# A change to a kernel

A Trainium2 kernel in raw Bass. Each change is traced through the code before it is run; then its result is given, and at the end why.

## The inputs

From the reference program:

~~~python
kernel_name = 'mk_cond_seq_d2_seqx_r2_331cf4'
~~~

The reference program's inputs, by name, type and shape:

~~~text
x: float32 [4, 1024, 512]
cond_1024: float32 [4, 512]
L0_cond_ln_g: float32 [512]
L0_cond_ln_b: float32 [512]
L0_cond_Wg: float32 [512, 512]
L0_cond_bg: float32 [512]
L0_cond_Wb: float32 [512, 512]
L0_cond_bb: float32 [512]
L0_cond_Wqkv: float32 [1536, 512]
L0_cond_bqkv: float32 [1536]
L0_cond_Wp: float32 [512, 512]
L0_cond_bp: float32 [512]
L0_cond_W1: float32 [2048, 512]
L0_cond_b1: float32 [2048]
L0_cond_W2: float32 [512, 2048]
L0_cond_b2: float32 [512]
L1_cond_g1: float32 [512]
L1_cond_w_ada1: float32 [1024, 512]
L1_cond_b_ada1: float32 [1024]
L1_cond_w_qkv: float32 [1536, 512]
L1_cond_b_qkv: float32 [1536]
L1_cond_w_proj: float32 [512, 512]
L1_cond_b_proj: float32 [512]
L1_cond_g2: float32 [512]
L1_cond_w_ada2: float32 [1024, 512]
L1_cond_b_ada2: float32 [1024]
L1_cond_w_fc1: float32 [2048, 512]
L1_cond_b_fc1: float32 [2048]
L1_cond_w_fc2: float32 [512, 2048]
L1_cond_b_fc2: float32 [512]
~~~

## The kernel

This version passes the check below. Parts that the changes do not touch are left out, as marked.

~~~python
from contextlib import ExitStack
from itertools import islice
import concourse.bass as bass
from concourse import mybir
FP32, BF16, F32R = mybir.dt.float32, mybir.dt.bfloat16, mybir.dt.float32r
ALU = mybir.AluOpType
ACT = mybir.ActivationFunctionType
AX = mybir.AxisListType
P = 128
B, T, D = 4, 1024, 512
H, HD = 16, 32
FF = 2048
TT = T // P
KC = D // P
FC = FF // P
HALF = 512
# ... lines 17 to 29 left out
W_AT = {name: i for i, (name, _, _) in enumerate(TERNARY)}
STREAMS = [("ada1", "ada2"), ("qkv", "proj"), ("fc1",), ("fc2",)]
SHAPES = {"ada1": (2, 2 * D), "ada2": (2, 2 * D), "qkv": (KC, D), "proj": (KC, D), "fc1": (KC, D), "fc2": (KC, D)}
PIECES = [[(W_AT[name], a, c, *SHAPES[name]) for name in names for _, k, n in [TERNARY[W_AT[name]]]
           for a in range(0, k, SHAPES[name][0]) for c in range(0, n, SHAPES[name][1])] for names in STREAMS]
PIECE = 4 * D
VECTORS = [("ln_g", KC), ("ln_b", KC), ("bg", KC), ("bb", KC), ("g1", KC), ("g2", KC), ("b_ada1", 2 * KC), ("b_ada2", 2 * KC)]
ROW = {name: sum(n for _, n in VECTORS[:i]) for i, (name, _) in enumerate(VECTORS)}
ROWS = sum(n for _, n in VECTORS)
class Chain:
    def __init__(self, eng, sem, start=0, total=None):
        self.eng, self.sem, self.start, self.total, self.n = eng, sem, start, total, 0
    def mark(self, ins):
        self.n += 1
        return ins.then_inc(self.sem, 1)
    def wait(self):
        self.eng.wait_ge(self.sem, self.start + self.n)
    def wait_alone(self):
        self.wait()
# ... lines 49 to 71 left out
def prepare(nc, ins, mods, wq, dws):
    Pending.mods, Pending.wq, Pending.dws = mods, wq, dws
    Pending.xq = nc.dram_tensor("xq1", [B, P, TT, D], BF16).ap()
# ... lines 75 to 77 left out
class Attention:
# ... lines 79 to 101 left out
    def __init__(self, nc, ctx, sems, name, scale, out_scale, ident, stage, staged, values, tok, ps, prior=None):
        sb = lambda n, s, d: ctx.enter_context(nc.sbuf_tensor(name + n, s, d))
        sem = lambda n: sems.new(name + n)
        self.nc, self.scale, self.out_scale, self.ident = nc, scale, out_scale, ident
# ... lines 106 to 139 left out
    def buffers(self, nc, sb):
# ... lines 141 to 146 left out
        self.ones = sb("unit", [P, HD], FP32)
# ... lines 148 to 155 left out
    def setup_pool(self, pool):
        ch = Chain(pool, self.s_set)
        def fill(ap, value):
            ch.mark(pool.memset(ap, value))
            ch.wait()
# ... lines 161 to 164 left out
        for u, sums in enumerate((3 * HD, 0)):
            for r in range(0, P, HD):
                if r != sums:
                    ch.mark(pool.affine_select(out=self.fold[:, u, 0:HD], in_=self.fold[:, u, 0:HD], compare_op=ALU.not_equal,
                                               fill=1.0, base=-r, pattern=[[-1, HD]], channel_multiplier=1))
                    ch.wait()
# ... lines 171 to 202 left out
    def first_loads(self, sp, b, some=range(3)):
        for j in some:
            self.load(sp, b, H * b + j, 0, j)
    def run_sp(self, sp, b, late, after, extra=None, ready=None):
        if ready:
            ready()
        def head(i, k, N, ok, steps):
            if ok(k + 3):
                self.load(sp, b, N + 3, i + (k + 3) // NJ, (k + 3) % NJ)
            elif ok(k + 2):
                for j in range(NJ):
                    sp.wait_ge(self.s_load[j], self.LD * NQ * (b + 1))
                late()
# ... lines 216 to 263 left out
    def m_transpose(self, pe, N, u):
        pe.wait_ge(self.s_mlo, N + 1)
        pe.transpose(self.mt_ps[u], self.mh[:, :].bitcast(FP32), self.ident).then_inc(self.s_mt, 1)
# ... lines 267 to 275 left out
    def values_round(self, pe, E, r):
# ... lines 277 to 281 left out
        used = [j for j, n in enumerate(self.SUM_USED) if n == r]
        pe.wait_ge(self.s_exp, CHUNKS * E + max(TT * half + kt for half, kt in self.VALUES[r] if kt != self.SUM) + 1 + self.EXP_CREDIT)
        pe.wait_ge(self.s_sum, 2 * self.PER_HALF * E + used[-1] + 1)
        for c, (half, kt) in enumerate(self.VALUES[r]):
# ... lines 286 to 289 left out
            mm = pe.matmul(self.ot[half % 2][HD * c:HD * (c + 1), :], weights, tile, start=r == rounds[0], stop=r == rounds[-1])
        mm.then_inc(self.s_pv, 1)
    def out_transpose(self, pe, U, u):
        pe.wait_ge(self.s_ots, U + 1 + 1)
        for t in range(4):
            for c in range(P // HD):
                mm = pe.matmul(self.ot[u][HD * c:HD * (c + 1), t * (HD + 1):(t + 1) * (HD + 1)],
                               self.ots[:, u, t * P + HD * c:t * P + HD * (c + 1)], self.fold[:, u, :], start=True, stop=True)
        mm.then_inc(self.s_otr, 1)
# ... lines 299 to 351 left out
    def warm(self, act, b):
        act.wait_ge(self.s_one, b)
        act.activation(self.one[:, :], self.ident[:, 0:1], ACT.Exp).then_inc(self.s_one, 1)
# ... lines 355 to 419 left out
def layer0(nc, ins, mod, x_in, x_out, ss1, ident, ps):
    ctx, sems = ExitStack(), Semaphores(nc)
    with ctx:
        sb = lambda n, s, d: ctx.enter_context(nc.sbuf_tensor("a_" + n, s, d))
        sem = lambda n: sems.new("a_" + n)
# ... lines 425 to 428 left out
        def kept(name, shape, other, wanted):
            at = -(-nc.sbuf_base // 32) * 32
            return keep.enter_context(nc.sbuf_tensor(name, shape, FP32)), nc.alloc_sbuf_tensor_at("a_" + other, wanted, F32R, offset=at)
# ... lines 432 to 435 left out
        stage = Pending.stage = [keep.enter_context(nc.sbuf_tensor(n, [P, KC, T], F32R)) for n in ("qh", "ql", "kh", "kl")]
        s_hi, s_lo = sem("hi"), sem("lo")
        att = Pending.att = Attention(nc, keep, sems, "a_", 1.0, float(D) ** -0.5, ident, stage, (s_hi, s_lo), xv, tok, ps)
# ... lines 439 to 444 left out
        mod_p = sb("mod_p", [P, 2 * B * KC], FP32)
        mod_e = sb("mod_e", [P, 4 * B * KC], FP32)
        mod_t = sb("mod_t", [4 * B * KC, P], FP32)
        cT = sb("cT", [P, KC, B], FP32)
        cqT = sb("cqT", [P, KC, B], BF16)
        cam = sb("cam", [B, 1 + B], FP32)
        cs = sb("cs", [P, 6, B], FP32)
        vT = sb("vT", [P, ROWS], FP32)
        emb = sb("emb", [P, 2, 2 * KC, B], FP32)
        unit = sb("all_one", [P, P], FP32)
        r1 = sb("r1", [P, 2, TT], FP32)
        am1 = sb("am1", [P, 5, TT], FP32)
        dq_t = mod_t[0:TT, :]
        part = sb("part", [P, len(PIECES), max(len(g) for g in PIECES)], FP32)
        inv = sb("inv", [P, len(TERNARY)], FP32)
        late = [t[:, :, :].bitcast(FP32).rearrange("p k t -> p (k t)") for t in stage]
        wp = late[0][:, 0:KC * D].rearrange("p (k n) -> p k n", k=KC)
        mod_r = late[0][:, KC * D:(KC + 2) * D].rearrange("p (i d) -> p i d", i=2)
        bp = late[0][:, (KC + 2) * D:(KC + 3) * D]
        oT = late[1].rearrange("p (k t) -> p k t", k=KC)
        h1 = late[2].rearrange("p (t d) -> p t d", t=TT)
        xn = late[3].rearrange("p (t d) -> p t d", t=TT)
# ... lines 467 to 472 stand in the diff
        rs = [sb(f"rs{i}", [P, TT], FP32) for i in range(2)]
        nm = sb("nm", [P, TT], FP32)
        st1 = sb("st1", [P, TT, 6], FP32)
        s_w, s_late = sem("w_in"), sem("late_in")
        s_x, s_res = sem("x_in"), sem("res_in")
# ... lines 478 to 482 left out
        s_nm = sem("nm")
        s_ghi, s_glo, s_ones = sem("w_hi"), sem("w_lo"), sem("ones")
        s_gin, s_gout = [sem(f"w_hi_in{g}") for g in range(5)], [sem(f"w_hi_out{g}") for g in range(5)]
        s_qk, s_next = sem("qk"), sem("next_in")
        s_vp, s_val = sem("vp"), sem("val")
# ... lines 488 to 493 stand in the diff
        s_vw, s_clip, s_tern, s_wout = (sem(n) for n in ("v_weights", "clip", "tern", "wout"))
        s_emb, s_ve, s_mode, s_mte, s_rowse = (sem(n) for n in ("emb", "v_emb", "mod_e", "mod_e_t", "rows_e"))
        s_g1_in, s_sd2, s_v1, s_n1, s_n2 = (sem(n) for n in ("g1_in", "sd2", "v_next", "n1", "n2"))
        s_sc1, s_rnd1, s_q1, s_dq, s_qout = (sem(n) for n in ("sc1", "rnd1", "q1", "dq", "q1_out"))
        s_dqt, s_dqrow = sem("dq_t_ps"), sem("dq_row_ok")
        UN = 2 * KC
        mods, wq, dws = Pending.mods, Pending.wq, Pending.dws
# ... lines 501 to 521 left out
        OUTS = 16 * (TT + 2)
        SUM_AT = ((4, 5, 6, 7), (None, None, 3, 4), (None, None, 3, 4), (None, None, 3, 4))
        ROUND_AT = ((10, 11, 12, 13),) + ((8, 9, 17, 18),) * 3
        TERN_AT = ((11, 12, 13, 14),) + ((10, 12, 19, 21),) * 3
        TOT_AT, INV_AT = (8, 6, 6, 6), (9, 6, 6, 6)
        EMB_AT, MODE_AT, MTE_AT, ROWSE_AT = 15, 16, 17, 18
        total = lambda i: ps[:, 7, 448 + i:449 + i]
# ... lines 529 to 536 stand in the diff
        table = lambda t, i: t.rearrange("p (b i k) -> p i k b", b=B, i=2)[:, i, :, :]
        mod_col = lambda b, i, k: mod_p[:, 2 * KC * b + KC * i + k:2 * KC * b + KC * i + k + 1]
        UNITS = [(m, c) for q in range(KC) for c in range(2) for m in (q, KC + q)]
        BANKS = (0, 1, 2, 6)
        bank = lambda v: BANKS[v % len(BANKS)]
        PRE = 8
        MT = 20
        HALVES = [(c, k) for c in range(2) for k in range(KC)]
        def batches(eng, front, batch):
            front(0)
            for b in range(B):
                batch(b, b == B - 1)
        with nc.Block() as block:
            @block.sync
            def _(sp):
                def front(b):
                    sp.dma_start(xn, x_in[bass.ds(b * T, T), :].rearrange("(t p) d -> p t d", p=P)).then_inc(s_x, 16)
                def weights(b, some):
                    for j in some:
                        i, a, c, k, n = PIECES[b][j]
                        sp.dma_start(piece(b, j).rearrange("p (k n) -> p k n", k=k),
                                     ins["w_" + TERNARY[i][0]][a * P:(a + k) * P, c:c + n].rearrange("(k p) n -> p k n", p=P)).then_inc(s_wl, 16)
                def store_hi(g):
                    for i in range(2) if g == KC else (g,):
                        sp.wait_ge(s_ghi, (KC if g == KC else 0) + i + 1)
                        sp.dma_start(Pending.w_hi[:, (KC if g == KC else 0) + i, :], HOMES[i].bitcast(FP32)).then_inc(s_gout[g], 16)
                def load_hi(g):
                    for i in range(2) if g == KC else (g,):
# ... lines 565 to 577 stand in the diff
                    weights(0, range(4))
                    sp.wait_ge(s_rows0, 1)
                    sp.dma_start(mod.rearrange("b i (k p) -> (b i k) p", p=P), mod_t[0:2 * B * KC, :]).then_inc(s_mout, 16)
                def quantized(b):
                    if b < B - 1:
                        sp.wait_ge(s_wout, 16 * (2 + done(b + 1) - done(1) + 2))
# ... lines 584 to 591 left out
                def batch(b, last):
                    def late():
                        if not last:
                            front(b + 1)
                        sp.wait_ge(s_mout, 16)
                        sp.dma_start(h1, x_in[bass.ds(b * T, T), :].rearrange("(t p) d -> p t d", p=P)).then_inc(s_res, 16)
                        sp.dma_start(wp, ins["wpT"].rearrange("(k p) n -> p k n", p=P)).then_inc(s_late, 16)
                        sp.dma_start(mod_r.rearrange("p i d -> p (i d)"),
                                     mod[bass.ds(b, 1), :, :].rearrange("a i d -> a (i d)").broadcast_to([P, 2 * D])).then_inc(s_late, 16)
                        sp.dma_start(bp, rows(ins["bp"], P)).then_inc(s_late, 16)
# ... lines 602 to 624 left out
                    att.run_sp(sp, b, late, after, ready=ready)
# ... lines 626 to 651 left out
            def _(pool):
                pool.memset(unit[:, :], 1.0).then_inc(s_unit, 1)
                pool.wait_ge(s_unit, 1)
# ... lines 655 to 660 left out
                def batch(b, last):
                    if b:
                        shift(b - 1)
                    for n, j in enumerate(ORDER(b)) if b else ():
# ... lines 665 to 668 left out
                    if b == 0:
                        pool.wait_ge(s_rowse, 1)
                        for i in range(2):
                            pool.dma_start(mods[i + 1].rearrange("b i (k p) -> (b i k) p", p=P),
                                           mod_t[2 * B * KC * i:2 * B * KC * (i + 1), :]).then_inc(s_wout, 16)
# ... lines 674 to 688 left out
                batches(pool, lambda b: None, batch)
                pool.wait_ge(s_wout, 16 * (2 + done(B) - done(1)))
            @block.tensor
            def _(pe):
                def front(b, prior):
                    for n, (c, k) in enumerate(HALVES):
# ... lines 695 to 700 stand in the diff
                        for i in range(4):
                            mm = pe.transpose(ps[:, n, i * P:(i + 1) * P], xn[:, 4 * c + i, k * P:(k + 1) * P], ident)
                        mm.then_inc(s_tr, 1)
                def token_scales(b):
# ... lines 705 to 724 stand in the diff
                    att.credits_pe(pe)
                def batch(b, last):
                    def ready(g, i):
                        if b == 0:
                            pe.wait_ge((s_ghi, s_glo)[i], KC + 2 if g == KC else g + 1)
                        elif i == 0:
                            pe.wait_ge(s_gin[g], (32 if g == KC else 16) * b)
                    for v in range(2 * UN + TT):
# ... lines 733 to 744 left out
                        for i, (hw, hh) in enumerate(((True, True), (False, True), (True, False))):
# ... lines 746 to 749 left out
                            for k in range(KC):
# ... lines 751 to 758 left out
                                mm = pe.matmul(ps[:, bank(v), :], lhs, rhs, start=(i, k) == (0, 0), stop=(i, k) == (2, KC - 1))
                        mm.then_inc(s_qk if v < 2 * UN else s_vp, 1)
                        if 0 <= v - PRE < att.PRELUDE:
                            att.prelude_pe(pe, b, v - PRE)
                        if v == TOT_AT[b]:
                            for j, (i, _, _, _, _) in enumerate(PIECES[b]):
                                pe.wait_ge(s_wsum, done(b) + j + 1)
                                mm = pe.matmul(total(i), unit[:, :], part[:, b, j:j + 1], start=j == 0 or PIECES[b][j - 1][0] != i,
                                               stop=j + 1 == len(PIECES[b]) or PIECES[b][j + 1][0] != i)
                            mm.then_inc(s_tot, 1)
                        if b == 0 and v == EMB_AT:
                            pe.wait_ge(s_tern, len(PIECES[0]))
                            pe.wait_ge(s_inv, len(STREAMS[0]))
                            for i in range(2):
                                for c in range(2 * KC):
                                    for k in range(KC):
                                        mm = pe.matmul(emb_ps[:, i, c, :],
                                                       ternary(0, 2 * i + k // 2)[:, k % 2 * 2 * D + c * P:k % 2 * 2 * D + (c + 1) * P],
                                                       cqT[:, k, :], start=k == 0, stop=k == KC - 1)
                            mm.then_inc(s_emb, 1)
                        if b == 0 and v == MTE_AT:
                            pe.wait_ge(s_mode, 1)
                            pe.transpose(mode_ps, mod_e[:, :], ident).then_inc(s_mte, 1)
# ... lines 782 to 791 left out
                    for n, (c, k) in enumerate(HALVES):
                        for i in range(4):
                            mm = pe.transpose(ps[:, n, i * P:(i + 1) * P], tok[:, 4 * c + i, k * P:(k + 1) * P], ident)
                        mm.then_inc(s_op, 1)
# ... lines 796 to 798 left out
                    for t in range(TT):
                        for k in range(KC):
                            mm = pe.matmul(ps[:, t, :], oT[:, k, t * P:(t + 1) * P], wp[:, k, :],
                                           start=k == 0, stop=k == KC - 1)
                        mm.then_inc(s_y, 1)
                    if not last:
                        front(b + 1, b)
# ... lines 806 to 810 left out
            def _(act):
# ... lines 812 to 814 left out
                def modulate(b, some):
                    for n in some:
                        c, k = HALVES[n]
                        to = h_hi[:, k, c * HALF:(c + 1) * HALF]
                        if c:
                            act.wait_ge(s_trG, KC * b + k + 1)
                            act.activation(to, ps[:, n, :], ACT.Copy).then_inc(s_trA, 1)
                            continue
                        act.wait_ge(s_tr, UN * b + n + 1)
                        act.activation(to, ps[:, n, :], ACT.Identity,
                                       bias=mod_col(b, 1, k), scale=mod_col(b, 0, k)).then_inc(s_trA, 1)
                        act.activation(ps[:, n, :], ps[:, n, :], ACT.Identity,
                                       bias=mod_col(b, 1, k), scale=mod_col(b, 0, k)).then_inc(s_trF, 1)
                def split(g):
                    if g < KC:
                        act.activation(group(g), cut(w, g), ACT.Copy).then_inc(s_ghi, 1)
                        return
                    act.wait_ge(s_qk, 8)
                    for i in range(2):
                        act.wait_ge(s_gout[i], 16)
                        act.activation(value_hi(i), w[:, 2 * i:2 * i + 2, 2 * D:3 * D], ACT.Copy).then_inc(s_ghi, 1)
# ... lines 836 to 839 left out
                def square(b, t):
                    act.wait_ge(s_x1, TT * b + t + 1 + 1)
                    act.wait_ge(s_ss, TT * b + t + 1)
                    act.activation(att.ots[:, t % 2, :], xs[:, t, :], ACT.Square, accum_out=ss1[:, bass.ds(TT * b + t, 1)]).then_inc(s_ss, 1)
                def root(b):
                    act.wait_ge(s_ss, TT * (b + 1) + 1)
# ... lines 846 to 855 stand in the diff
                def batch(b, last):
                    def unit_work(v):
                        if v in SUM_AT[b]:
                            if b:
                                act.wait_ge(s_ss, TT * b + 1)
                            absolute(b, SUM_AT[b].index(v))
# ... lines 862 to 873 left out
                    for v, (m, c) in enumerate(UNITS):
# ... lines 875 to 880 left out
                        if b == 0 and v % 4 == 1:
                            split(v // 4 + 1)
# ... lines 883 to 896 left out
                    for n, (c, k) in enumerate(HALVES):
# ... lines 898 to 902 left out
                    for t in range(TT + 1):
# ... lines 904 to 917 left out
                        if not last and t == 6:
                            modulate(b + 1, range(2))
                    if not last:
                        modulate(b + 1, range(2, UN))
# ... lines 922 to 934 left out
            def _(dve):
                FRONT, TAIL = TT + 1 + TT - 1 + 1, 3 * TT + TT + 2
                def stats(ch, t):
                    ch.mark(dve.bn_stats(st[:, t, :], xn[:, t, :]))
# ... lines 939 to 945 left out
                def normalize(ch, b):
# ... lines 947 to 949 left out
                    ch.wait()
                    for t in range(TT):
                        dve.tensor_scalar(xn[:, t, :], xn[:, t, :], mv[0][:, t, 0:1], rs[0][:, t:t + 1],
# ... lines 953 to 966 left out
                def modulate(b, half):
                    for k in range(KC):
                        if half == 0:
                            exact(b, k)
                        rest(b, KC * half + k)
                def split(g):
                    if g < KC:
                        dve.wait_ge(s_ghi, g + 1)
                        dve.tensor_tensor(cut(w_lo, g), cut(w, g), group(g), ALU.subtract).then_inc(s_glo, 1)
                        return
                    for i in range(2):
# ... lines 978 to 990 stand in the diff
                    ch.mark(dve.reciprocal(cs[:, 1, :], cs[:, 0, :]))
                    ch.mark(dve.tensor_scalar(cs[:, 3, :], cs[:, 0, :], 1.0 / 127.0, None, ALU.mult))
                    ch.wait()
                    ch.mark(dve.tensor_scalar(cs[:, 2, :], cs[:, 1, :], 127.0, None, ALU.mult))
                    ch.wait()
                    ch.mark(dve.tensor_tensor(emb[:, 0, 0:KC, :], cT[:, :, :], along(2, KC), ALU.mult))
                    ch.wait()
                    ch.mark(dve.tensor_scalar(emb[:, 0, KC:2 * KC, :], emb[:, 0, 0:KC, :], MAGIC, None, ALU.add))
# ... lines 999 to 1005 stand in the diff
                    ch.wait()
                    ch.mark(dve.tensor_tensor(table(mod_p[:, :], 0), gam, across("ln_g"), ALU.mult))
# ... lines 1008 to 1013 stand in the diff
                def inverse_roots(ch, b):
                    dve.wait_ge(s_sd2, b + 1)
                    ch.mark(dve.reciprocal(r1[:, 1, :], r1[:, 0, :]))
                    ch.wait()
                    dve.wait_ge(s_g1_in, 16 * (b + 1))
                def modulated(b, t):
                    dve.scalar_tensor_tensor(buf(b)[:, t, :], xs[:, t, :], r1[:, 1, t:t + 1], g1[:, 0, :], ALU.mult, ALU.mult).then_inc(s_n1, 1)
# ... lines 1021 to 1023 left out
                def scales(ch, b):
                    ch.wait()
# ... lines 1026 to 1028 left out
                    ch.wait()
                    ch.mark(dve.reciprocal(am1[:, 2, :], am1[:, 1, :]))
                    dve.tensor_scalar(am1[:, 4, :], am1[:, 1, :], dws[:, W_AT["qkv"]:W_AT["qkv"] + 1], 1.0 / 127.0, ALU.mult, ALU.mult).then_inc(s_dq, 1)
                    ch.wait()
# ... lines 1033 to 1044 left out
                def embeddings():
# ... lines 1046 to 1049 left out
                    ch.wait()
                    for i in range(2):
                        ch.mark(dve.tensor_tensor(emb[:, i, :, :], emb_ps[:, i, :, :], along(4 + i, 2 * KC), ALU.mult))
                    ch.wait()
                    for i in range(2):
                        ch.mark(dve.tensor_tensor(emb[:, i, 0:KC, :], emb[:, i, 0:KC, :], across(f"b_ada{i + 1}"), ALU.add))
                    ch.wait()
                    for i in range(2):
                        t = mod_e[:, 2 * B * KC * i:2 * B * KC * (i + 1)]
                        ch.mark(dve.scalar_tensor_tensor(table(t, 0), emb[:, i, 0:KC, :], 1.0, across(f"g{i + 1}"), ALU.add, ALU.mult))
                        ch.mark(dve.tensor_tensor(table(t, 1), emb[:, i, KC:2 * KC, :], across(f"b_ada{i + 1}", KC, KC), ALU.add))
                    ch.wait()
                    dve.sem_inc(s_mode, 1)
                def first(b):
# ... lines 1064 to 1081 stand in the diff
                            m, c = UNITS[v]
                            dve.wait_ge(s_hi, 2 * UN * b + v + 1)
                            hi, lo = stage[0:2] if m < KC else stage[2:4]
                            cols = slice(c * HALF, (c + 1) * HALF)
                            dve.scalar_tensor_tensor(lo[:, m % KC, cols], ps[:, bank(v), :], bqk[:, m:m + 1],
                                                     hi[:, m % KC, cols], ALU.add, ALU.subtract).then_inc(s_lo, 1)
# ... lines 1088 to 1093 left out
                        if b == 0 and v % 4 == 2 and v < 2 * UN:
                            split(v // 4 + 1)
                        if v == INV_AT[b]:
                            dve.wait_ge(s_tot, b + 1)
                            for name in STREAMS[b]:
# ... lines 1099 to 1101 left out
                                chw.wait()
# ... lines 1103 to 1134 left out
                        if b == 0 and v == ROWSE_AT:
                            dve.wait_ge(s_mte, 1)
                            dve.wait_ge(s_mout, 16)
                            dve.tensor_copy(mod_t[:, :], mode_ps).then_inc(s_rowse, 1)
                    ch = Chain(dve, s_vf, FRONT * (b + 1), FRONT)
                    def spare(i):
                        if i == 0:
                            dve.wait_ge(s_res, 16 * (b + 1))
                            dve.wait_ge(s_late, 48 * (b + 1))
                            if not last:
                                dve.wait_ge(s_x, 16 * (b + 2))
# ... lines 1146 to 1152 left out
                    for n, (c, k) in enumerate(HALVES):
# ... lines 1154 to 1159 left out
                    for t in range(TT + 2):
# ... lines 1161 to 1164 left out
                        if 1 <= t <= TT:
                            dve.wait_ge(s_sd1, TT * b + t)
                            cht.mark(dve.reciprocal(rs[1][:, t - 1:t], sd[1][:, t - 1:t]))
                            cht.wait()
                            dve.tensor_scalar(nm[:, t - 1:t], mv[1][:, t - 1, 0:1], rs[1][:, t - 1:t], -1.0, ALU.mult, ALU.mult).then_inc(s_nm, 1)
                        if t >= TT and not last:
                            modulate(b + 1, t - TT)
# ... lines 1172 to 1199 left out
def layer1a(nc, ins, mod, wq, dws, x_in, x_out, ss1, ss2, ident, identb, ps):
    ctx, sems = ExitStack(), Semaphores(nc)
    with ctx:
        sb = lambda n, s, d: ctx.enter_context(nc.sbuf_tensor("b_" + n, s, d))
        sem = lambda n: sems.new("b_" + n)
        xv, tok, stage, w, wp = Pending.xv, Pending.tok, Pending.stage, Pending.w, Pending.wp
        s_hi, s_lo = sem("hi"), sem("lo")
        att = Attention(nc, ctx, sems, "b_", float(HD) ** -0.5, 1.0, ident, stage, (s_hi, s_lo), xv, tok, ps, Pending.att)
# ... lines 1208 to 1216 left out
        late = [t[:, :, :].bitcast(FP32).rearrange("p k t -> p (k t)") for t in stage]
        xq = late[2][:, 0:2 * T].bitcast(BF16).rearrange("p (t d) -> p t d", t=TT)
        xq = [xq[:, t, :] for t in range(TT)]
        bp = late[2][:, 3 * T:3 * T + D]
        s_w, s_late, s_bv = sem("bqk_in"), sem("late_in"), sem("bv_in")
        s_x, s_dqr, s_store = sem("x_in"), sem("dqr_in"), sem("store")
# ... lines 1223 to 1242 left out
        bv = late[2][:, 3 * T + D:3 * T + 2 * D]
        tokq = [att.vx[1][:, :, :].rearrange("p t d -> p (t d)").bitcast(BF16)] + [halves[:, t, 0, :] for t in range(TT - 1)]
        xres = att.p[:, 4:8, :].rearrange("p a (h n) -> p (a h) n", h=2)
        def qf(v):
            if v < EARLY:
                return late[v % 4 // 2][:, 3 * T + v % 2 * HALF:3 * T + (v % 2 + 1) * HALF]
# ... lines 1249 to 1260 left out
        def products(nxt, tail):
# ... lines 1262 to 1274 left out
            return [(kind, n, banks[i % len(banks)], order[i - len(banks)] if i >= len(banks) else None,
                     chunks.index((kind, n)) if (kind, n) in chunks else None) for i, (kind, n) in enumerate(order)]
# ... lines 1277 to 1287 left out
        with nc.Block() as block:
            @block.sync
            def _(sp):
                def front(b):
                    if b:
                        sp.dma_start(late[2][:, 0:2 * T].bitcast(BF16), Pending.xq[bass.ds(b, 1), :, :, :].rearrange("a p t d -> p (a t d)")).then_inc(s_x, 16)
                    sp.dma_start(dqr[:, :], Pending.dq_row[bass.ds(b, 1), :].broadcast_to([P, T])).then_inc(s_dqr, 16)
                    sp.dma_start(dqc[:, :], Pending.dq_col[bass.ds(b, 1), :, :].rearrange("a p t -> p (a t)")).then_inc(s_dqr, 16)
                def attend(b, last):
                    def late_load():
                        sp.dma_start(bp, rows(ins["b_proj"], P)).then_inc(s_late, 16)
                        if not last:
                            sp.dma_start(bv, rows(ins["b_v"], P)).then_inc(s_bv, 16)
                    def after():
                        if last:
                            sp.wait_ge(KINDS["V"][1], TT * B)
                            sp.wait_ge(s_store, 16 * TT + 16)
                            for dst, src in ((next_x[:, 0:TT, :], x_out[0:T, :].rearrange("(t p) d -> p t d", p=P)),
                                             (next_mod[:, 0, :, :].rearrange("p i d -> p (i d)"),
                                              rows(Pending.mods[2][0, :, :].rearrange("i d -> (i d)"), P)),
                                             (next_w1[:, :, :], wq["fc1"]), (next_b1[:, :], rows(ins["b_fc1"], P)),
                                             (next_b2[:, :], rows(ins["b_fc2"], P))):
                                sp.dma_start(dst, src).then_inc(s_next, 16)
                    def extra(n):
                        if n == 5 and not last:
                            for j in range(NJ):
                                sp.wait_ge(att.s_load[j], att.LD * (NQ * b + 2))
                            front(b + 1)
# ... lines 1316 to 1319 left out
                    for i, part in enumerate(s_res):
                        t = 2 * i
                        sp.dma_start(xres[:, t:t + 2, :], x_in[bass.ds(b * T + t * P, 2 * P), :].rearrange("(t p) d -> p t d", p=P)).then_inc(part, 16)
# ... lines 1323 to 1336 left out
                front(0)
                sp.dma_start(bqk[:, :], ins["b_qk"]).then_inc(s_w, 16)
                sp.dma_start(bv, rows(ins["b_v"], P)).then_inc(s_bv, 16)
# ... lines 1340 to 1344 left out
            def _(pool):
# ... lines 1346 to 1348 left out
                def work(order, nxt, tail):
# ... lines 1350 to 1354 left out
                    def rest(v):
                        pool.wait_ge(s_whole, (UN - EARLY) * nxt + v - EARLY + 1)
                        hi, lo = parts(v)
                        pool.tensor_tensor(lo, qf(v), hi.bitcast(FP32), ALU.subtract).then_inc(s_lo, 1)
# ... lines 1359 to 1376 left out
                pool.wait_ge(s_w, 16)
                rounds(pool, attend, work)
            @block.tensor
            def _(pe):
                att.credits_pe(pe)
                def product(kind, n, out, nxt, tail):
                    if kind in "XT":
                        src = tokq if kind == "T" else xq if nxt else first_xq
                        if kind == "X" and n == 0 and nxt:
                            pe.wait_ge(s_x, 16 * nxt)
                        for t in range(TT):
                            if kind == "T" and n == 0:
                                pe.wait_ge(s_q, TT * tail + t + 1)
                            mm = pe.transpose(out.bitcast(BF16)[:, t * P:(t + 1) * P], src[t][:, n * P:(n + 1) * P], identb)
                    else:
                        if n == 0:
                            pe.wait_ge(KINDS["T" if kind == "Y" else "X"][2], KC * ((tail if kind == "Y" else nxt) + 1))
                        for k in range(KC):
# ... lines 1395 to 1401 left out
                            mm = pe.matmul(out, lhs, rhs, start=k == 0, stop=k == KC - 1)
                    mm.then_inc(KINDS[kind][1], 1)
# ... lines 1404 to 1438 left out
            def _(act):
# ... lines 1440 to 1459 left out
                def high(n, nxt, tail):
                    m, c = UNITS[n]
                    if n == 0:
                        act.wait_ge(s_w, 16)
# ... lines 1464 to 1472 left out
                def work(order, nxt, tail):
                    if nxt is None:
                        act.wait_ge(att.s_one, 1)
                        act.activation(att.one[:, :], ident[:, 0:1], ACT.Sqrt).then_inc(att.s_one, 1)
                    for i, (kind, n, bank, before, part) in enumerate(order):
# ... lines 1478 to 1508 left out
            def _(dve):
                SCT = 2 * TT + 1 + 3
                def scales(ch):
                    ch.wait()
                    ch.mark(dve.tensor_scalar(am[:, 1, :], am[:, 0, :], Q_EPS, None, ALU.max))
                    ch.wait()
                    ch.mark(dve.reciprocal(am[:, 2, :], am[:, 1, :]))
                    ch.mark(dve.tensor_scalar(am[:, 4, :], am[:, 1, :], dws[:, W_AT["proj"]:W_AT["proj"] + 1], 1.0 / 127.0, ALU.mult, ALU.mult))
                    ch.wait()
# ... lines 1518 to 1540 left out
                def low(v, nxt):
                    dve.wait_ge(s_hi, UN * nxt + v + 1)
                    hi, lo = parts(v)
                    dve.scalar_tensor_tensor(lo, qf(v), bqk[:, UNITS[v][0]:UNITS[v][0] + 1], hi,
# ... lines 1545 to 1563 left out
                def work(order, nxt, tail):
                    if tail is not None:
# ... lines 1566 to 1569 left out
                        cht.wait()
# ... lines 1571 to 1589 left out
                dve.wait_ge(s_w, 16)
# ... lines 1591 to 1593 left out
def layer1b(nc, ins, mod, wq, dws, x_in, out, ss2, identb, ps):
# ... lines 1595 to 1599 left out
    with ctx:
        sb = lambda n, s, d: ctx.enter_context(nc.sbuf_tensor("c_" + n, s, d))
        sem = lambda n: sems.new("c_" + n)
# ... lines 1603 to 1623 left out
        s_x = [sem(f"xin{b}") for b in range(B)]
# ... lines 1625 to 1628 left out
        s_xn, s_xm, s_xs, s_xb = sem("xn"), sem("xm"), sem("xs"), sem("xb_ok")
# ... lines 1630 to 1646 left out
        with nc.Block() as block:
            @block.sync
            def _(sp):
                for b in range(1, B):
                    sp.dma_start(x[:, TT * b:TT * (b + 1), :], x_in[b * T:(b + 1) * T, :].rearrange("(t p) d -> p t d", p=P)).then_inc(s_x[b], 16)
# ... lines 1652 to 1662 left out
            def _(pool):
# ... lines 1664 to 1666 left out
                def modulate(n, r):
                    pool.wait_ge(s_xn, n + 1)
                    pool.tensor_tensor(tk[:, r % 2, :], tk[:, r % 2, :], mt(n, 0), ALU.mult).then_inc(s_xm, 1)
# ... lines 1670 to 1674 left out
                steps(pool, ((6, modulate), (6, shift), (6, bias)), all_mod)
            @block.tensor
            def _(pe):
                def x_transpose(n, r):
                    pe.wait_ge(s_q[0], n + 1)
                    pe.wait_ge(s_xtc, n + 1)
                    for k in range(KC):
                        mm = pe.transpose(xt_ps[:, k * P:(k + 1) * P], xq[:, r % 2, k * P:(k + 1) * P], identb)
                    mm.then_inc(s_xt, 1)
                def fc1(n, r):
                    pe.wait_ge(s_xtc, n + 1 + 1)
                    for j in range(4):
                        if j % 2 == 0:
                            pe.wait_ge(s_h, 2 * n + j // 2 + 1)
                        for k in range(KC):
                            mm = pe.matmul(f1[:, j, :], xqT[:, r % 2, k, :], w1[:, k, j * HALF:(j + 1) * HALF],
                                           start=k == 0, stop=k == KC - 1)
                        mm.then_inc(s_f1, 1)
                def h_transpose(n, r):
                    pe.wait_ge(s_q[1], n + 1)
                    for k in range(FC):
                        if k % 8 == 0:
                            pe.wait_ge(s_hc, 2 * n + k // 8 + 1)
                        mm = pe.transpose(ht_ps[k // 8][:, k % 8 * P:(k % 8 + 1) * P], hq[:, r % 2, k * P:(k + 1) * P], identb)
                        if k % 8 == 7:
                            mm.then_inc(s_ht, 1)
                def fc2(c):
                    def stage(n, r):
# ... lines 1703 to 1705 left out
                        for k in range(8 * c, 8 * c + 8):
                            mm = pe.matmul(f2, hT[:, r % 2, k, :], w2[:, k, :], start=k == 0, stop=k == FC - 1)
                        if c:
                            mm.then_inc(s_f2, 1)
# ... lines 1710 to 1712 left out
            def _(act):
# ... lines 1714 to 1719 left out
                def all_x():
                    for b in range(1, B):
                        act.wait_ge(s_x[b], 16)
# ... lines 1723 to 1746 left out
            def _(dve):
# ... lines 1748 to 1751 left out
                for i, name in enumerate(("fc1", "fc2")):
# ... lines 1753 to 1807 left out
def build(nc, ins, x_in, x_out):
    ctx = ExitStack()
    with ctx:
# ... lines 1811 to 1814 left out
        ident = ctx.enter_context(nc.sbuf_tensor("ident", [P, P], FP32))
        identb = ctx.enter_context(nc.sbuf_tensor("identb", [P, P], BF16))
# ... lines 1817 to 1820 left out
        with nc.Block() as block:
            @block.gpsimd
            def _(pool):
                identity(pool, ident[:, :], s_id)
            @block.vector
            def _(dve):
                dve.wait_ge(s_id, 2)
                dve.tensor_copy(identb[:, :], ident[:, :]).then_inc(s_id, 1)
                dve.wait_ge(s_id, 3)
        prepare(nc, ins, mods, wq, dws)
        ps = ctx.enter_context(nc.psum_tensor("ps", [P, 8, HALF], FP32))
        layer0(nc, ins, mods[0], x_in, x1, ss1[:, :], ident[:, :], ps)
        layer1a(nc, ins, mods[1], wq, dws, x1, x2, ss1[:, :], ss2[:, :], ident[:, :], identb[:, :], ps)
        layer1b(nc, ins, mods[2], wq, dws, x2, x_out, ss2[:, :], identb[:, :], ps)
def kernel(**inputs):
# ... lines 1836 to 1843 left out
    arrays = {
        "x": a["x"].reshape(B * T, D), "c": a["cond_1024"], "cT": a["cond_1024"].T,
        "wqkvT": w0, "bqk": b0[:2 * D].reshape(2 * KC, P).T, "bv": b0[2 * D:],
        "wpT": a[l0 + "Wp"].T, "bp": a[l0 + "bp"], "wgT": a[l0 + "Wg"].T, "wbT": a[l0 + "Wb"].T,
# ... lines 1848 to 1854 left out
    ins = {n: nc.dram_tensor("in_" + n, v.shape, mybir.dt.from_np(v.dtype), kind="ExternalInput").ap()
           for n, v in arrays.items()}
    out = nc.dram_tensor("out", (B * T, D), FP32, kind="ExternalOutput").ap()
    build(nc, ins, ins["x"], out)
    r = run_bass_kernel_spmd(nc, [{"in_" + n: v for n, v in arrays.items()}], core_ids=[0])
    return r.results[0]["out"].reshape(B, T, D)
~~~

## The check

Each version is built for the chip and then run in the instruction-level simulator with its race detector on. The run must end, and the outputs must be finite and agree with the reference within bounds. A version can fail by a data race, a semaphore race, a deadlock, NaN or inf, wrong values, a read of memory that it has not written, or a refusal by the build. The simulator fills memory that was never written with NaN and refuses most reads of bytes that still belong to an earlier tile.

## Change 1, to the kernel above

~~~diff
--- before.py
+++ after.py
@@ -467,6 +467,7 @@
         wgb = late[0].rearrange("p (i k n) -> p i k n", i=2, k=KC)
         c4 = late[1][0:B, 0:D]
         vrow = late[1][0:ROWS, D:D + P]
+        gb_rows = late[1][0:B, 2 * D:4 * D].rearrange("b (i d) -> b i d", i=2)
         st = sb("st", [P, TT, 6], FP32)
         mv = [sb(f"mv{i}", [P, TT, 2], FP32) for i in range(2)]
         sd = [sb(f"sd{i}", [P, TT], FP32) for i in range(2)]
@@ -488,6 +489,7 @@
         s_op, s_opA, s_opD = sem("op"), sem("opA"), sem("opD")
         s_y, s_xb, s_h1 = sem("y"), sem("xb"), sem("h1")
         s_var1, s_sd1, s_zt, s_hb, s_x1, s_ss = (sem(n) for n in ("var1", "sd1_ok", "zt", "hb", "x1", "ss_ok"))
+        s_x0, s_ct, s_gbc, s_gbt = (sem(n) for n in ("x_in_half", "cT_in", "gb_rows", "gb_t"))
         s_small, s_wgb, s_unit, s_cd, s_cb, s_vt_ps = (sem(n) for n in ("small", "wgb_in", "unit_ok", "cd", "cb", "vec_t"))
         s_gb, s_mod0, s_mt0, s_rows0, s_pro = (sem(n) for n in ("gb", "mod0", "mod0_t", "rows0", "v_pro"))
         s_mout, s_wl, s_wsum, s_tot, s_inv, s_wr = (sem(n) for n in ("mout", "wl", "wsum", "tot", "inv_ok", "wr"))
@@ -529,8 +531,9 @@
         emb_ps = ps[:, 7, 0:4 * B * KC].rearrange("p (i c b) -> p i c b", i=2, b=B)
         mode_ps = ps[0:4 * B * KC, 7, P:2 * P]
         vec_ps = ps[:, 4, 0:ROWS]
-        gb_ps = ps[:, 6, 0:2 * KC * B].rearrange("p (i c b) -> p i c b", i=2, b=B)
-        cam_ps = ps[:, 5, 0:B]
+        gb_row_ps = ps[0:B, 5:7, :]
+        gb_ps = ps[:, 4, P:P + 2 * KC * B].rearrange("p (i c b) -> p i c b", i=2, b=B)
+        cam_ps = ps[:, 7, P:P + B]
         mod0_ps = ps[0:2 * B * KC, 7, 0:P]
         across = lambda name, n=KC, at=0: vT[:, ROW[name] + at:ROW[name] + at + n].rearrange("p (c a) -> p c a", a=1).broadcast_to([P, n, B])
         along = lambda i, n: cs[:, i, :].rearrange("p (a b) -> p a b", a=1).broadcast_to([P, n, B])
@@ -565,13 +568,14 @@
                         sp.wait_ge(s_gout[g], 32 if g == KC else 16)
                         sp.dma_start(HOMES[i].bitcast(FP32), Pending.w_hi[:, (KC if g == KC else 0) + i, :]).then_inc(s_gin[g], 16)
                 def first(b):
+                    for lo, landed in ((0, s_x0), (4, s_x)):
+                        sp.dma_start(xn[:, lo:lo + 4, :], x_in[lo * P:(lo + 4) * P, :].rearrange("(t p) d -> p t d", p=P)).then_inc(landed, 16)
+                    sp.dma_start(cT[:, :, :], ins["cT"].rearrange("(k p) b -> p k b", p=P)).then_inc(s_ct, 16)
+                    for i, n in enumerate(("wgT", "wbT")):
+                        sp.dma_start(wgb[:, i, :, :], ins[n].rearrange("(k p) n -> p k n", p=P)).then_inc(s_wgb, 16)
                     sp.dma_start(c4, ins["c"]).then_inc(s_small, 16)
-                    sp.dma_start(cT[:, :, :], ins["cT"].rearrange("(k p) b -> p k b", p=P)).then_inc(s_small, 16)
                     for name, n in VECTORS:
                         sp.dma_start(vrow[ROW[name]:ROW[name] + n, :], ins[name].rearrange("(k p) -> k p", p=P)).then_inc(s_small, 16)
-                    for i, n in enumerate(("wgT", "wbT")):
-                        sp.dma_start(wgb[:, i, :, :], ins[n].rearrange("(k p) n -> p k n", p=P)).then_inc(s_wgb, 16)
-                    front(0)
                     for dst, src in ((w[:, :, :], ins["wqkvT"].rearrange("(k p) n -> p k n", p=P)),
                                      (bqk[:, :], ins["bqk"]), (bv[:, :], rows(ins["bv"], P))):
                         sp.dma_start(dst, src).then_inc(s_w, 16)
@@ -695,6 +699,12 @@
                         if k == 0:
                             pe.wait_ge(s_z, TT * b + 4 * (c + 1))
                         if b == 0 and n == 4:
+                            pe.wait_ge(s_mod0, 1)
+                            pe.transpose(mod0_ps, mod_p[:, :], ident).then_inc(s_mt0, 1)
+                            pe.wait_ge(s_unit, 1)
+                            pe.wait_ge(s_cd, 1)
+                            pe.matmul(cam_ps, unit[0:B, :], cam[:, 1:1 + B], start=True, stop=True).then_inc(s_cb, 1)
+                        if b == 0 and n == 7:
                             pe.wait_ge(s_rows0, 1)
                         if prior is not None:
                             pe.wait_ge(s_h1, TT * prior + n + 1)
@@ -705,20 +715,19 @@
                     pe.wait_ge(s_dq, b + 1)
                     pe.transpose(dq_ps, am1[:, 4, :], ident).then_inc(s_dqt, 1)
                 def first(b):
-                    pe.wait_ge(s_small, 16 * (2 + len(VECTORS)))
+                    pe.wait_ge(s_ct, 16)
+                    for i in range(2):
+                        pe.wait_ge(s_wgb, 16 * (i + 1))
+                        for k in range(KC):
+                            mm = pe.matmul(gb_row_ps[:, i, :], cT[:, k, :], wgb[:, i, k, :], start=k == 0, stop=k == KC - 1)
+                        mm.then_inc(s_gb, 1)
+                    pe.wait_ge(s_small, 16 * (1 + len(VECTORS)))
                     pe.transpose(vec_ps, vrow, ident[0:ROWS, 0:ROWS]).then_inc(s_vt_ps, 1)
-                    pe.wait_ge(s_unit, 1)
-                    pe.wait_ge(s_cd, 1)
-                    pe.matmul(cam_ps, unit[0:B, :], cam[:, 1:1 + B], start=True, stop=True).then_inc(s_cb, 1)
-                    pe.wait_ge(s_wgb, 32)
                     for i in range(2):
+                        pe.wait_ge(s_gbc, i + 1)
                         for c in range(KC):
-                            for k in range(KC):
-                                mm = pe.matmul(gb_ps[:, i, c, :], wgb[:, i, k, c * P:(c + 1) * P], cT[:, k, :],
-                                               start=k == 0, stop=k == KC - 1)
-                    mm.then_inc(s_gb, 1)
-                    pe.wait_ge(s_mod0, 1)
-                    pe.transpose(mod0_ps, mod_p[:, :], ident).then_inc(s_mt0, 1)
+                            mm = pe.transpose(gb_ps[:, i, c, :], gb_rows[:, i, c * P:(c + 1) * P], ident[0:B, 0:B])
+                    mm.then_inc(s_gbt, 1)
                     front(0, None)
                     pe.wait_ge(s_w, 16 * 3)
                     pe.wait_ge(att.s_set, att.SET)
@@ -846,10 +855,10 @@
                     act.activation(r1[:, 0, :], ss1[:, TT * b:TT * (b + 1)], ACT.Sqrt, bias=RMS_EPS, scale=1.0 / D).then_inc(s_sd2, 1)
                 def first(b):
                     roots(0)
+                    act.wait_ge(s_w, 16 * 3)
+                    split(0)
                     act.wait_ge(s_mod0, 1)
                     modulate(0, range(UN))
-                    act.wait_ge(s_w, 16 * 3)
-                    split(0)
                     att.credits_act(act)
                 def rounded(b, t):
                     act.activation(buf(b)[:, t, :], buf(b)[:, t, :], ACT.Identity, bias=MAGIC, scale=am1[:, 3, t:t + 1]).then_inc(s_rnd1, 1)
@@ -978,13 +987,17 @@
                         dve.wait_ge(s_ghi, KC + i + 1)
                         dve.tensor_tensor(w_lo[:, 2 * i:2 * i + 2, 2 * D:3 * D], w[:, 2 * i:2 * i + 2, 2 * D:3 * D], value_hi(i),
                                           ALU.subtract).then_inc(s_glo, 1)
-                def conditions(ch):
-                    dve.wait_ge(s_small, 16 * (2 + len(VECTORS)))
+                def vectors(ch):
+                    for i in range(2):
+                        dve.wait_ge(s_gb, i + 1)
+                        dve.tensor_copy(gb_rows[:, i, :], gb_row_ps[:, i, :]).then_inc(s_gbc, 1)
+                    dve.wait_ge(s_small, 16 * (1 + len(VECTORS)))
                     ch.mark(dve.tensor_reduce(cam[:, 0:1], c4, AX.X, ALU.max, apply_absolute_value=True))
                     ch.wait()
                     dve.tensor_scalar(cam[:, 1:1 + B], ident[0:B, 0:B], cam[:, 0:1], None, ALU.mult).then_inc(s_cd, 1)
                     dve.wait_ge(s_vt_ps, 1)
                     ch.mark(dve.tensor_copy(vT[:, :], vec_ps))
+                def conditions(ch):
                     dve.wait_ge(s_cb, 1)
                     ch.mark(dve.tensor_scalar(cs[:, 0, :], cam_ps, Q_EPS, None, ALU.max))
                     ch.wait()
@@ -999,7 +1012,8 @@
                     ch.wait()
                     ch.mark(dve.tensor_scalar(cqT[:, :, :], emb[:, 0, KC:2 * KC, :], MAGIC, None, ALU.subtract))
                 def style(ch):
-                    dve.wait_ge(s_gb, 1)
+                    ch.wait()
+                    dve.wait_ge(s_gbt, 1)
                     gam, bet = emb[:, 1, 0:KC, :], emb[:, 1, KC:2 * KC, :]
                     ch.mark(dve.tensor_tensor(gam, gb_ps[:, 0, :, :], across("bg"), ALU.add))
                     ch.mark(dve.tensor_tensor(bet, gb_ps[:, 1, :, :], across("bb"), ALU.add))
@@ -1008,6 +1022,7 @@
                     ch.mark(dve.tensor_tensor(gam, gam, across("ln_b"), ALU.mult))
                     ch.wait()
                     dve.tensor_tensor(table(mod_p[:, :], 1), bet, gam, ALU.add).then_inc(s_mod0, 1)
+                def rows0():
                     dve.wait_ge(s_mt0, 1)
                     dve.tensor_copy(mod_t[0:2 * B * KC, :], mod0_ps).then_inc(s_rows0, 1)
                 NEXT = 1 + TT + 2
@@ -1064,18 +1079,22 @@
                     att.credits_dve(dve)
                     dve.sem_inc(s_x1, 1)
                     chp = Chain(dve, s_pro)
-                    conditions(chp)
-                    dve.wait_ge(s_x, 16)
                     ch = Chain(dve, s_vf, 0, FRONT)
+                    dve.wait_ge(s_x0, 16)
                     for t in range(TT):
+                        if t == 4:
+                            dve.wait_ge(s_x, 16)
                         stats(ch, t)
                     aggregate(ch)
                     normalize(ch, 0)
+                    vectors(chp)
                     style(chp)
-                    modulate(0, 0)
-                    modulate(0, 1)
                     dve.wait_ge(s_w, 16 * 3)
                     split(0)
+                    modulate(0, 0)
+                    rows0()
+                    conditions(chp)
+                    modulate(0, 1)
                 def batch(b, last):
                     for v in range(2 * UN + TT):
                         if v < 2 * UN:
~~~

### Trace

**Step 1. Hunks in order.**
- 467: `gb_rows`, a view of `late[1]` partitions 0:4, columns 1024:2048.
- 488: semaphores `s_x0`, `s_ct`, `s_gbc`, `s_gbt`.
- 529: `gb_row_ps` in banks 5 and 6; `gb_ps` to bank 4 columns 128:160; `cam_ps` to bank 7 columns 128:132.
- 565: SP `first`: x in two halves (`s_x0`, `s_x`), cT on `s_ct`, weights earlier, `s_small` now 1 + 8 DMAs.
- 695: PE `front`: mod0 transpose and cam matmul at n == 4; the `s_rows0` wait goes from n == 4 to n == 7.
- 705: PE `first`: row matmuls, vec transpose, eight small transposes.
- 846: ACT: `split(0)` before `modulate`.
- 978, 999, 1008: DVE: `vectors`, shorter `conditions`, `style` waits on `s_gbt`, new `rows0`.
- 1064: DVE order: stats, normalize, vectors, style, split(0), modulate(0,0), rows0, conditions, modulate(0,1).

**Step 2. New view and operands.** `c4` takes `late[1]` columns 0:512, `vrow` 512:640, `gb_rows` 1024:2048, so the three are disjoint. `gb_row_ps[:, i, :]` is [4, 512] fp32, one bank per i. The matmul takes cT[:, k, :] ([128, 4]) as stationary and wgb[:, i, k, :] ([128, 512]) as moving, giving [4, 512]. The transpose takes a [4, 128] slice and `ident[0:B, 0:B]` and gives [128, 4], the shape of `gb_ps[:, i, c, :]`. Legal, and the mathematics is the old product transposed.

**Step 3. Loads and their counts.** `s_small` is raised by c4 and by the eight VECTORS entries: 9 × 16 = 144, and both waits ask 16 * (1 + 8) = 144. `s_ct` reaches 16 and is waited at 16.

`s_wgb` is shared by two DMAs in flight, and PE now waits `16 * (i + 1)`. At i = 0 the wait for 16 can be met by a mixture of increments from both DMAs. The Trainium skill warns of exactly this: two in-flight DMAs sharing a semaphore can satisfy the wait before the first has landed. The matmul for i = 0 would then read part of wgb before it lands. That is a possible semaphore race. The passing code waited for the full 32.

`s_small` and the rest are waited only at their totals. `s_x` gets 16 from the second half, and batch 1's front brings it to 32, which matches `16 * (b + 2)` at b = 0.

**Step 4. Banks 4 and 7.** PE writes `vec_ps` in bank 4, raises `s_vt_ps`, then writes `gb_ps` in bank 4 once `s_gbc` reaches 1 and 2. DVE raises `s_gbc` to 2, then waits `s_small`, reduces c4, scales, and runs `tensor_copy(vT[:, :], vec_ps)`. Does anything order that read against PE's transposes into the same bank? PE waits only for `s_gbc`, and DVE waits only for `s_vt_ps`, which precedes the transposes. Nothing orders them, though the columns are disjoint. In usual timing eight short transposes end while DVE is still reducing, so a collision is possible rather than certain.

Bank 7 has the same pattern: the cam matmul follows the mod0 transpose with no wait on DVE's read of `mod0_ps`. Before the change these had banks of their own.

**Step 5. DVE up to style.** stats needs `s_x0` and `s_x`; normalize raises `s_z`. `vectors` waits `s_gb` 1 and 2, which PE raises from DMA inputs alone. `s_vt_ps` also needs only DMAs. `style` waits `s_gbt`, and PE raises that after `s_gbc` 2, already given. `style` then raises `s_mod0`. No cycle so far.

**Step 6. The moved wait on `s_rows0`.** PE `front(0, None)` at n = 0..3 needs `s_z` and transposes into banks 0..3. At n = 4 it waits `s_mod0`, transposes mod0, waits `s_unit` and `s_cd`, does cam, then fills bank 4. n = 5 and 6 fill banks 5 and 6. At n = 7 it does `pe.wait_ge(s_rows0, 1)` before `pe.transpose(ps[:, 7, ...])`, whose last transpose raises `s_tr` to 8.

`s_rows0` is raised only by `rows0()` on DVE, which now stands after `modulate(0, 0)`. So, does `modulate(0, 0)` need n = 7?

The code is `for k in range(KC): if half == 0: exact(b, k); rest(b, KC * half + k)`. All four `exact(0, k)` calls, k = 0..3, are therefore in the half-0 call. The body of `exact` is left out, but its role shows on ACT:

`if c: act.wait_ge(s_trG, KC * b + k + 1); act.activation(to, ps[:, n, :], ACT.Copy)`.

For n = 4 + k, ACT does not wait on `s_tr` at all, and it copies with no scale or bias. For n < 4 it applies `scale=mod_col(b, 0, k)` itself. Bank 4 + k must hold modulated values by the time `s_trG` reaches k + 1, so another engine must modulate it in PSUM. GpSimd cannot reach PSUM, and PE raises only `s_tr` there. That leaves DVE. `rest` is likely not that writer, since it runs in both halves, 2 * KC times per batch. `exact(b, k)`, called once per k, is the one with KC counts per batch.

**Step 7. The cycle by hand.** `exact(0, 0)` uses bank 4 (needs `s_tr` 5), `exact(0, 1)` bank 5 (6), `exact(0, 2)` bank 6 (7): all served by PE at n = 4, 5, 6. `exact(0, 3)` uses bank 7 and needs `s_tr` at 8. PE is at n = 7, waiting for `s_rows0` at 1. DVE gives that only in `rows0()`, after `modulate(0, 0)` returns. ACT waits for `s_trG` at 4 for n = 7 and can release neither.

In the old order `style` itself ended with the `s_rows0` increment, ahead of `modulate(0, 0)`, so no such cycle existed. If `exact` did not wait for the transposes, it would modulate unwritten bank content, and ACT's `s_trG` wait would not cover PE.

**Step 8. Remaining places.** ACT `split(0)` needs only `s_w`, and DVE's `split(0)` needs `s_ghi` 1, which ACT raises before any modulation. That order is free of a cycle. `conditions` after `rows0` has `s_cb` available from n = 4, and `cam_ps` in bank 7 would be read beside PE's n = 7 transposes, which wait only for `s_rows0`. Those write columns 0:512 over `cam_ps` with no order against DVE's read: a further race, reached only if the run passed the cycle.

**Step 9. Weighing.** The shared `s_wgb` wait and the bank 4 pair depend on timing or on how strictly the detector judges. The wait of PE at n = 7 on `s_rows0`, against DVE's `exact(0, 3)` on the transposes of n = 7, blocks on every schedule. The forecast is that the run stops in the prologue with PE, DVE and ACT waiting on one another; an unordered bank access reported earlier is the main alternative.

Verdict before the run: it deadlocks (chance of passing: 3 in 100).

### Result

The version failed with a semaphore race.

~~~text
SemaphoreRace: PE (I-3346) waits for semaphore $181 a_wgb_in >= 16, which can be met by SP (I-88) (incremented it to 16) and also by SP (I-89) (incremented it to 32): on hardware the wait may pass after either.
~~~

## Trying a fix

Step 3 found it: I-88 and I-89 are the two `wgb` DMAs, both raising $181 `a_wgb_in`, so 16 names neither. Each wait needs its own total. Steps 6 and 7's `s_rows0` cycle and the unordered bank 4 and 7 accesses of steps 4 and 8 are mended too.

~~~diff
--- before.py
+++ after.py
@@ -573,5 +573,5 @@
                     sp.dma_start(cT[:, :, :], ins["cT"].rearrange("(k p) b -> p k b", p=P)).then_inc(s_ct, 16)
                     for i, n in enumerate(("wgT", "wbT")):
-                        sp.dma_start(wgb[:, i, :, :], ins[n].rearrange("(k p) n -> p k n", p=P)).then_inc(s_wgb, 16)
+                        sp.dma_start(wgb[:, i, :, :], ins[n].rearrange("(k p) n -> p k n", p=P)).then_inc((s_ct, s_wgb)[i], 16)
                     sp.dma_start(c4, ins["c"]).then_inc(s_small, 16)
                     for name, n in VECTORS:
@@ -716,7 +716,6 @@
                     pe.transpose(dq_ps, am1[:, 4, :], ident).then_inc(s_dqt, 1)
                 def first(b):
-                    pe.wait_ge(s_ct, 16)
                     for i in range(2):
-                        pe.wait_ge(s_wgb, 16 * (i + 1))
+                        pe.wait_ge((s_ct, s_wgb)[i], (32, 16)[i])
                         for k in range(KC):
                             mm = pe.matmul(gb_row_ps[:, i, :], cT[:, k, :], wgb[:, i, k, :], start=k == 0, stop=k == KC - 1)
@@ -724,4 +723,5 @@
                     pe.wait_ge(s_small, 16 * (1 + len(VECTORS)))
                     pe.transpose(vec_ps, vrow, ident[0:ROWS, 0:ROWS]).then_inc(s_vt_ps, 1)
+                    pe.wait_ge(s_pro, 2)
                     for i in range(2):
                         pe.wait_ge(s_gbc, i + 1)
@@ -1092,7 +1092,8 @@
                     dve.wait_ge(s_w, 16 * 3)
                     split(0)
+                    conditions(chp)
+                    chp.wait()
+                    rows0()
                     modulate(0, 0)
-                    rows0()
-                    conditions(chp)
                     modulate(0, 1)
                 def batch(b, last):
~~~

`s_ct` now totals 32 for cT and the first matrix, `s_wgb` 16 for the second, and each is waited at its total. `s_pro` at 2 marks the `vT` copy, before the transposes into bank 4. `s_cb` and `s_mt0` come from n == 4, so DVE can raise `s_rows0` before `exact` likely needs n == 7. The main risk is a left-out user of `s_wgb`, or a buffer that the earlier `split(0)` overwrites. Chance of passing: 77 in 100.

The patched version passed the check.

The run confirms that the patched version passes in the simulator; it was not run on a chip. The patch cures the fault. It gives up the place of `rows0()` and `conditions(chp)` after `modulate(0, 0)`, and PE's small transposes now wait for the `vT` copy. The `s_rows0` cycle that the fix also mends rests on the left-out body of `exact`. No run tested the `s_pro` wait, `chp.wait()` or the new DVE order alone.

## Why change 1 failed

A threshold on a shared semaphore is sound only if one set of increments can meet it. Before the change the only printed wait on `s_wgb` was for 32, the total of both loads, which no partial sum can reach.

A chip could be harmed too. The Trainium skill's DMA page says a DMA's 16 increments come from engines that finish independently, and that two DMAs in flight on one semaphore can let the wait pass before the first has landed; it reports stale partitions on trn2.

The trace in hindsight. Step 3 found the real cause, with the right lines and reason. Step 9 went wrong: it set the `s_wgb` wait aside as depending "on timing or on how strictly the detector judges". The rule concerns which increments can meet the wait, and the printed lines already show two unordered ones for 16.

Step 9 also overlooked position. `pe.wait_ge(s_wgb, 16 * (i + 1))` stands in PE's `first` before `front(0, None)`, so it is met before the wait at n = 7 on which the forecast rested.

The cycle in steps 6 and 7 is likely but not shown: the body of `exact` was inferred, and the run was refused for the semaphore race. The patched version does not have it: `rows0()` now precedes `modulate(0, 0)`. Step 4's bank 4 pair is ordered there by `pe.wait_ge(s_pro, 2)`, and the bank 7 pairs of steps 4 and 8 by `conditions(chp)`, which waits `s_cb` and reads `cam_ps` before `rows0()` releases n = 7. Step 4 was probably wrong to call its bank 7 pair unordered in the failing version: if `exact(0, 0)` waits for the n = 4 transposes, as step 7 infers, then the read of `mod0_ps` in `rows0()`, which stood after `modulate(0, 0)`, already followed the cam matmul.

To carry over. When a wait for the total of several DMAs on one semaphore is split into partial thresholds, check that each threshold can be met by only one set of increments; an increment that a wait does not count is safe if it is ordered after the wait or after the increments that the wait counted. Loads in flight together have neither order, so a wait on a semaphore that they share must ask for their total. Rank such a wait by where it stands on its engine, ahead of a block further down.
